# A change to a kernel

A Trainium2 kernel in Tile. Each change is traced through the code before it is run; then its result is given, and at the end why.

## The inputs

The reference program's inputs, by name, type and shape:

~~~text
x: float32 [1, 256, 256, 128]
L0_conv_mask: float32 [1, 256, 256]
L0_conv_ln_w: float32 [128]
L0_conv_ln_b: float32 [128]
L0_conv_w_tri: float32 [128, 4]
L0_conv_w_q: float32 [128, 128]
L0_conv_w_k: float32 [128, 128]
L0_conv_w_v: float32 [128, 128]
L0_conv_w_g: float32 [128, 128]
L0_conv_b_g: float32 [128]
L0_conv_w_o: float32 [128, 128]
L0_conv_b_o: float32 [128]
L1_conv_Wa1: float32 [128, 16]
L1_conv_ba1: float32 [16]
L1_conv_Wa2: float32 [128, 16]
L1_conv_ba2: float32 [16]
L1_conv_Wb1: float32 [128, 16]
L1_conv_bb1: float32 [16]
L1_conv_Wb2: float32 [128, 16]
L1_conv_bb2: float32 [16]
L1_conv_ln2_g: float32 [16]
L1_conv_ln2_b: float32 [16]
L1_conv_Wg: float32 [128, 128]
L1_conv_bg: float32 [128]
L1_conv_Wz: float32 [16, 128]
L1_conv_bz: float32 [128]
L2_conv_ln_in_w: float32 [128]
L2_conv_ln_in_b: float32 [128]
L2_conv_Wga: float32 [128, 128]
L2_conv_bga: float32 [128]
L2_conv_Wla: float32 [128, 128]
L2_conv_bla: float32 [128]
L2_conv_Wgb: float32 [128, 128]
L2_conv_bgb: float32 [128]
L2_conv_Wlb: float32 [128, 128]
L2_conv_blb: float32 [128]
L2_conv_ln_o_w: float32 [128]
L2_conv_ln_o_b: float32 [128]
L2_conv_Wgo: float32 [128, 128]
L2_conv_bgo: float32 [128]
L2_conv_Wlo: float32 [128, 128]
L2_conv_blo: float32 [128]
L3_conv_w1: float32 [1, 9, 128, 1]
L3_conv_b1: float32 [1]
L3_conv_w2: float32 [1, 9, 128, 128]
L3_conv_b2: float32 [128]
~~~

## The kernel

This version passes the check below. Parts that the changes do not touch are left out, as marked.

~~~python
from contextlib import ExitStack
from functools import partial
import concourse.bass as bass
import concourse.tile as tile
from concourse import mybir
from concourse.masks import make_identity
from concourse._compat import with_exitstack
F32 = mybir.dt.float32
AF = mybir.ActivationFunctionType
ALU = mybir.AluOpType
AX = mybir.AxisListType
DRAM = bass.MemoryType.DRAM
PSUM = bass.MemoryType.PSUM
P = 128
N = 256
D = 128
T = N * N
SC = 2048
NSC = T // SC
CK = 512
NH = 4
HC = 32
# ... lines 23 to 25 left out
TAPS = 9
@with_exitstack
def kernel_body(ctx: ExitStack, tc: tile.TileContext, a: dict, out: bass.AP):
# ... lines 29 to 31 left out
    dram = ctx.enter_context(tc.tile_pool(name="dram", bufs=1, space=DRAM))
    def rows(name, n):
        return dram.tile([n, T + PAD], F32, name=name)[:, 0:T]
    xT = rows("xT", D)
    triD = dram.tile([5, T], F32, name="triD")
    rsD = dram.tile([1, T], F32, name="rsD")
    mbD = dram.tile([N, N], F32, name="mbD")
    x1T = rows("x1T", D)
    abD = rows("abD", 32)
    znD = rows("znD", 16)
    x2T = rows("x2T", D)
    aD = dram.tile([P, D, 2 * N], F32, name="aD")
    bD = dram.tile([P, D, 2 * N], F32, name="bD")
    vrD = dram.tile([1, T], F32, name="vrD")
    rs2D = dram.tile([1, T], F32, name="rs2D")
    rkD = dram.tile([1, T], F32, name="rkD")
    kD = rows("kD", D)
    x3T = rows("x3T", D)
    NP = N + 8
# ... lines 51 to 55 left out
    eD = dram.tile([1, N * NP], F32, name="eD")
    const = ctx.enter_context(tc.tile_pool(name="const", bufs=1))
    ident = const.tile([P, P], F32, name="ident")
    make_identity(nc, ident)
    ones = const.tile([P, P], F32, name="ones")
# ... lines 61 to 75 stand in the diff
        nc.gpsimd.affine_select(
            out=gmat, in_=gmat, compare_op=ALU.is_ge, fill=0.0, base=base,
            pattern=[[-4 * sign, 32], [0, 4]], channel_multiplier=sign,
        )
    gmat = gmat.rearrange("p a b -> p (a b)")
    epst = const.tile([P, 1], F32, name="epst")
    nc.vector.memset(epst, EPS)
    def weight(name):
        src = a[name]
        t = const.tile([src.shape[0], src.shape[1]], F32, name=name + "_sb")
        nc.gpsimd.dma_start(t, src)
        return t
    def column(name):
        src = a[name]
        t = const.tile([src.shape[0], 1], F32, name=name + "_sb")
        nc.gpsimd.dma_start(t, src.unsqueeze(1))
# ... lines 92 to 96 left out
    for i, n in enumerate(("q", "k", "v", "g", "tri")):
# ... lines 98 to 102 left out
    for t, b, i in ((u1, ub1, "1"), (u2, ub2, "2")):
        for j, ab in enumerate("ab"):
            nc.gpsimd.dma_start(t[:, 16 * j : 16 * j + 16], a[f"L1_conv_W{ab}{i}"])
            for q in range(4):
                nc.gpsimd.dma_start(
                    b[32 * q + 16 * j : 32 * q + 16 * j + 16, :], a[f"L1_conv_b{ab}{i}"].unsqueeze(1)
                )
# ... lines 110 to 122 stand in the diff
    w2 = const.tile([P, 6, D], F32, name="w2")
    b2w = const.tile([P, 6], F32, name="b2w")
    for i, n in enumerate(W2):
        nc.gpsimd.dma_start(w2[:, i, :], a[f"L2_conv_W{n}"])
        nc.gpsimd.dma_start(b2w[:, i : i + 1], a[f"L2_conv_b{n}"].unsqueeze(1))
    sel = const.tile([P, 32], F32, name="sel")
    nc.vector.tensor_tensor(sel, ident[:, 0:32], ident[:, 32:64], ALU.add)
    nc.vector.tensor_tensor(sel, sel, ident[:, 64:96], ALU.add)
    nc.vector.tensor_tensor(sel, sel, ident[:, 96:128], ALU.add)
# ... lines 132 to 136 left out
    nc.gpsimd.dma_start(b1, a["L3_conv_b1"].unsqueeze(0).to_broadcast([P, 1]))
    w2c = const.tile([P, D], F32, name="w2c")
    nc.gpsimd.dma_start(w2c, a["L3_conv_w2"][0, 4])
    b2 = column("L3_conv_b2")
    fill = const.tile([TAPS, 2, 8], F32, name="fill")
    nc.vector.memset(fill[:, 0, :], 0.0)
# ... lines 143 to 150 stand in the diff
                nc.tensor.transpose(dst[:, u, t_ * P : (t_ + 1) * P], src[:, t_, u * P : (u + 1) * P], ident)
    def gn_part(stats, lo, hi, name):
        mv = const.tile([P, 2], F32, name=name)
        nc.vector.bn_aggr(mv, stats[:, lo:hi, :].rearrange("p n s -> p (n s)"))
        return mv
    def gn_merge(a, b, wa, name):
        mv = const.tile([P, 2], F32, name=name)
        d = const.tile([P, 2], F32, name=name + "_d")
        nc.vector.tensor_tensor(d[:, 0:1], a[:, 0:1], b[:, 0:1], ALU.subtract)
        nc.vector.scalar_tensor_tensor(mv[:, 0:1], d[:, 0:1], wa, b[:, 0:1], ALU.mult, ALU.add)
        nc.vector.scalar_tensor_tensor(d[:, 1:2], d[:, 0:1], wa * (1 - wa), d[:, 0:1], ALU.mult, ALU.mult)
# ... lines 162 to 171 stand in the diff
        ) as sb:
            pm = ps.tile([P, 1], F32, name=name + "_pm")
            nc.tensor.matmul(pm, lhsT=gmat, rhs=mv[:, 0:1], start=True, stop=True)
            mean = const.tile([P, 1], F32, name=name + "_mean")
            nc.vector.tensor_copy(mean, pm)
            d = sb.tile([P, 1], F32, name=name + "_d")
            nc.vector.tensor_sub(d, mv[:, 0:1], mean)
            nc.vector.scalar_tensor_tensor(d, d, d, mv[:, 1:2], ALU.mult, ALU.add)
            pv = ps.tile([P, 1], F32, name=name + "_pv")
            nc.tensor.matmul(pv, lhsT=gmat, rhs=d, start=True, stop=True)
            sd = sb.tile([P, 1], F32, name=name + "_sd")
            nc.scalar.activation(sd, pv, AF.Sqrt, bias=epst)
            rstd = const.tile([P, 1], F32, name=name + "_rstd")
            nc.vector.reciprocal(rstd, sd)
        return mean, rstd
    stats_pool = ctx.enter_context(tc.tile_pool(name="stats", bufs=2))
    def new_stats(name):
        return stats_pool.tile([P, T // CK, 6], F32, name=name, tag="gn_stats")
    stats0 = new_stats("stats0")
    layer0 = ExitStack()
    l0 = layer0.enter_context(tc.tile_pool(name="l0", bufs=1))
    mbT = l0.tile([P, 2, N], F32, name="mbT")
    wf = w0[:, : 4 * D]
    wt = l0.tile([P, 32], F32, name="wt")
    cqkg = l0.tile([P, 3], F32, name="cqkg")
# ... lines 197 to 203 stand in the diff
    RES = NSC // 2 + 2
    with tc.tile_pool(name="x0", bufs=1) as xres, tc.tile_pool(name="p0", bufs=3) as sb:
        held = {s: xres.tile([P, SC], F32, name=f"x0_{s}") for s in range(RES, NSC)}
        with tc.tile_pool(name="p0ps", bufs=3, space=PSUM) as ps, tc.tile_pool(
            name="f0ps", bufs=2, space=PSUM
        ) as fps, tc.tile_pool(name="f0", bufs=1) as wk, tc.manual_schedule():
            xts, loaded = {}, {}
            def load0(s):
                if s < NSC:
                    xts[s] = sb.tile([P, 2, 8, D], F32, name="p0_x", tag="xt")
                    nc.sync.dma_start(
                        xts[s], x_tok[s * SC : (s + 1) * SC, :].rearrange("(c p k) d -> p c k d", p=P, k=8)
                    )
            def folds():
                nc.vector.tensor_scalar(mk, mk, -1.0, INF, ALU.add, ALU.mult)
                nc.gpsimd.dma_start(mbD.rearrange("(t p) n -> p t n", p=P), mk)
                pt = fps.tile([P, 2, N], F32, name="f0_mk", tag="f0")
# ... lines 221 to 223 left out
                pq = fps.tile([P, 3], F32, name="f0_pq", tag="f0")
                for j, i in enumerate((0, 1, 3)):
# ... lines 226 to 234 left out
                pc = fps.tile([P, 4 * D], F32, name="f0_pc", tag="f0")
# ... lines 236 to 238 left out
                pc = fps.tile([P, NH], F32, name="f0_pc", tag="f0")
                nc.tensor.matmul(pc, lhsT=cen, rhs=w0[:, 4 * D :], start=True, stop=True)
                pv = fps.tile([P, D + NH], F32, name="f0_pv", tag="f0")
# ... lines 242 to 244 left out
                nc.vector.tensor_copy(cv, pv[:, :D].unsqueeze(1).to_broadcast([P, 4, D]))
                nc.vector.tensor_copy(ctri, pv[:, D:])
                pb = fps.tile([P, 1], F32, name="f1_z", tag="f0")
                nc.tensor.matmul(pb, lhsT=wz0, rhs=ln2b, start=True, stop=True)
# ... lines 249 to 258 stand in the diff
                        pb2[:, i : i + 1], lhsT=w2[:, i, :], rhs=lnib if i < 5 else lnob, start=True, stop=True
                    )
                yield
                nc.vector.tensor_tensor(b2w, b2w, pb2, ALU.add)
# ... lines 263 to 265 left out
                for lo, hi in ((0, 4), (4, 6)):
                    pc = fps.tile([P, (hi - lo) * D], F32, name="f0_pc2", tag="f0")
# ... lines 268 to 272 left out
                pb2 = fps.tile([P, TAPS + 1], F32, name="f0_ps", tag="f0")
# ... lines 274 to 279 left out
                nc.vector.scalar_tensor_tensor(kcol[:, 1:2], pk, -1.0, b2, ALU.mult, ALU.subtract)
# ... lines 281 to 286 left out
            for s in range(NSC):
                xt = xts.pop(s)
                xc = held[s] if s in held else sb.tile([P, SC], F32, name="p0_xc", tag="xs")
# ... lines 290 to 308 left out
                if s == NSC - 2:
                    mv_first = gn_part(stats0, 0, T // CK - 4, "gn0_a")
# ... lines 311 to 315 left out
        loaded = {s: loaded[s] for s in fresh}
        def fetch():
            if to_load:
                s = to_load.pop(0)
                loaded[s] = sb.tile([P, SC], F32, name="p1_xc", tag="xs")
# ... lines 321 to 325 left out
        for _ in range(5):
# ... lines 327 to 340 left out
        G = 4
# ... lines 342 to 355 left out
        with tc.tile_pool(name="p1", bufs=2) as wk_sb, tc.tile_pool(
            name="p1ps", bufs=4, space=PSUM
        ) as ps, tc.tile_pool(name="p1pe", bufs=1, space=PSUM) as psE:
            mw = wk_sb.tile([P, 32], F32, name="p1_mw", bufs=1)
            nc.vector.tensor_scalar(mw, wt, mneg, None, ALU.mult)
            pw = ps.tile([P, 32], F32, name="p1_pw", bufs=1)
# ... lines 362 to 364 left out
            with tc.manual_schedule():
                sums, late = [], []
                def store_pair(s, c, tr, queue):
                    queue.dma_start(triD[:, s * SC + c * CK : s * SC + (c + 1) * CK], tr[32 * c : 32 * c + 5, :])
                for i, s in enumerate(order):
                    xc = held[s] if s in held else loaded[s]
                    sq = sb.tile([P, SC], F32, name="p1_sq", tag="xt")
# ... lines 372 to 388 left out
                    for c in range(4):
                        store = partial(store_pair, s, c, tr)
                        if c == 3 or i == NSC - 2 and c == 2 or i == NSC - 1 and c > 0:
                            late.append(store)
                        else:
                            store(nc.gpsimd)
                    while len(sums) > (i < NSC - 1):
                        j, sq = sums.pop(0)
                        for c in range(4):
                            nc.tensor.matmul(
                                e2[32 * c : 32 * c + 32, :], lhsT=slide[:, 31 - j : 63 - j],
                                rhs=sq[:, c * CK : (c + 1) * CK], start=(j == order[0]), stop=(j == order[-1]),
# ... lines 401 to 406 left out
                nc.scalar.activation(rs0, rs0, AF.Square, bias=off[:, 4:5])
                nc.vector.tensor_tensor(rs0, e2, rs0, ALU.subtract)
                nc.vector.tensor_scalar(rs0, rs0, 0.0, None, ALU.max)
                nc.scalar.activation(rs0, rs0, AF.Sqrt, bias=epst)
                nc.vector.reciprocal(rs0, rs0)
    stats1 = new_stats("stats1")
    rzD = dram.tile([N // 4, 16, N], F32, name="rzD")
# ... lines 414 to 422 stand in the diff
        ) as psM, ExitStack() as by_hand:
            groups = {}
            rows = {}
            def load_x(g):
                x = sb.tile([P, GT], F32, name="p2_x", bufs=5)
                nc.sync.dma_start(x, xT[:, g * GT : (g + 1) * GT])
                groups[g] = dict(x=x)
            def load_rs(g):
                rs = sb.tile([P, GT], F32, name="p2_rs", bufs=1)
                nc.sync.dma_start(rs, rsD[:, g * GT : (g + 1) * GT].to_broadcast([P, GT]))
# ... lines 433 to 436 left out
            def centre(g):
                t = groups[g]
                t["xn"] = sb.tile([P, GT], F32, name="p2_xn")
                nc.scalar.activation(t["xn"], t["x"], AF.Identity, bias=mneg)
# ... lines 441 to 444 left out
            def tiles(g):
                t = groups[g]
                t["q"] = sb.tile([P, GT], F32, name="p2_q")
                t["k"] = sb.tile([P, GT], F32, name="p2_k")
                t["v"] = sb.tile([P, GT // P, D], F32, name="p2_v", bufs=3)
                t["g"] = sb.tile([P, GT], F32, name="p2_g", bufs=3)
                t["u"] = sb.tile([P, GT], F32, name="p2_u", bufs=3)
# ... lines 452 to 488 left out
            def bias(i, p):
# ... lines 490 to 494 left out
            def weigh(i):
                e, _ = rows[i]
# ... lines 497 to 501 left out
            def attend(i0):
                g, r0_ = divmod(i0, G)
                t = groups[g]
                t["o"] = psM.tile([P, 2, N], F32, name="p2_o", tag="p2_mm")
                for r in (r0_, r0_ + 1):
                    e, _ = rows[g * G + r]
                    for u in range(2):
                        for h in range(NH):
                            hp = slice(h * HC, (h + 1) * HC)
# ... lines 511 to 516 left out
                for r in (r0_, r0_ + 1):
                    _, es = rows.pop(g * G + r)
                    for h in range(NH):
                        hp = slice(h * HC, (h + 1) * HC)
                        nc.tensor.matmul(
                            t["z"][hp, :], lhsT=hot[:, r, :], rhs=es[:, h, :], start=(r == 0), stop=(r == G - 1)
                        )
            def gate(i0):
                g, r = divmod(i0, G)
                t = groups[g]
                rs_ = slice(r * N, (r + 2) * N)
                nc.vector.scalar_tensor_tensor(
                    t["u"][:, rs_], t["g"][:, rs_], 1.0, t["o"].rearrange("p r n -> p (r n)"), ALU.add, ALU.mult
                )
                if r == 0:
# ... lines 532 to 542 stand in the diff
                t["rb"] = rb
            def divide(g):
                t = groups[g]
                nc.gpsimd.tensor_tensor(t["u"], t["u"], t["rb"], ALU.mult)
            def output(g, c):
                t = groups[g]
                x1 = t["x"][:, c * CK : (c + 1) * CK]
                pd = psM.tile([P, CK], F32, name="p2_mm")
                nc.tensor.matmul(pd, lhsT=woh, rhs=t["u"][:, c * CK : (c + 1) * CK], start=True, stop=True)
                nc.vector.scalar_tensor_tensor(x1, pd, b_o, x1, ALU.add, ALU.add)
            def close(g, c):
# ... lines 554 to 560 stand in the diff
            tri = eb.tile([P, NH, 2, N], F32, name="tri", tag="p2_e")
            nc.sync.dma_start(
                tri.rearrange("p h t n -> p (h t) n"),
                triD[:NH, :].rearrange("h (t p n) -> p (h t) n", p=P, n=N),
# ... lines 565 to 571 left out
            rb = psS.tile([P, 2, CK], F32, name="p2i_rb", tag="p2_S")
            for c in range(2):
                nc.tensor.matmul(
                    rb[:, c, :], lhsT=sel[32 * c : 32 * c + 32, 0:1].to_broadcast([32, P]),
# ... lines 576 to 578 left out
            for w in range(2):
                for u in range(2):
                    nc.tensor.transpose(
                        pt[:, u, :].rearrange("p (s c w) -> p w c s", c=4, w=2)[:, w],
                        rs0[:, w * N + u * P : w * N + (u + 1) * P], ident,
                    )
            rsT = eb.tile([P, 2, N], F32, name="p2_rsT", tag="p2_es", bufs=5)
            nc.scalar.copy(rsT, pt)
            tiles(0)
            nc.vector.tensor_tensor(xn, xn, rb.rearrange("p c t -> p (c t)"), ALU.mult)
# ... lines 589 to 610 left out
            for j in range(2 * NG + 5):
                g, half = divmod(j, 2)
                now = j < 2 * NG
                back = 0 <= j - 2 < 2 * NG
                nxt = g + 1 if g + 1 < NG else None
# ... lines 616 to 634 left out
                if half == 1 and g + 2 < NG:
# ... lines 636 to 638 left out
                if now:
                    if j:
                        scores(2 * j)
                        bias(2 * j, 0)
                        bias(2 * j, 1)
# ... lines 644 to 649 left out
                if now:
                    weigh(2 * j)
                    scores(2 * j + 1)
                    bias(2 * j + 1, 0)
                if nxt:
                    project(nxt, "q", half)
                if out:
                    output(*out)
                if now:
                    bias(2 * j + 1, 1)
                if nxt:
                    project(nxt, "k", half)
                    project(nxt, "v", half)
                    project(nxt, "g", half)
                if out:
# ... lines 665 to 678 stand in the diff
        nc.vector.tensor_scalar(bad, pn, P - 0.5, None, ALU.is_lt)
        nc.vector.tensor_tensor(flag, bad[:, 0:1], bad[:, 1:2], ALU.max)
    again = nc.values_load(flag[0:1, 0:1], min_val=0, max_val=1)
    with tc.If(again > 0):
        general_attention(
            tc, dict(xT=xT, rsD=rsD, mbD=mbD, triD=triD, x1T=x1T),
# ... lines 685 to 692 stand in the diff
    vb2 = const.tile([P, 1], F32, name="vb2")
    wgf = const.tile([P, D], F32, name="wgf")
    bgf = const.tile([P, 1], F32, name="bgf")
    with tc.tile_pool(name="f1ps", bufs=1, space=PSUM) as ps:
        for w, wf_, ub, vb, n in ((u1, v1, ub1, vb1, "1"), (u2, v2, ub2, vb2, "2")):
            nc.vector.tensor_scalar(wf_, w, r1, None, ALU.mult)
            pb = ps.tile([P, 1], F32, name="f1_u" + n)
            for q in range(4):
                nc.tensor.matmul(pb[32 * q : 32 * q + 32, :], lhsT=wf_, rhs=m1, start=True, stop=True)
            nc.vector.tensor_tensor(vb, ub, pb, ALU.subtract)
        nc.vector.tensor_scalar(wgf, wg1, r1, None, ALU.mult)
# ... lines 704 to 836 stand in the diff
    nc.vector.tensor_scalar(slide2, slide, r2, None, ALU.mult)
    m2neg = const.tile([P, 1], F32, name="m2neg")
    nc.vector.tensor_scalar(m2neg, m2, -1.0, None, ALU.mult)
    mr2neg = const.tile([P, 1], F32, name="mr2neg")
    nc.vector.tensor_tensor(mr2neg, m2neg, r2, ALU.mult)
    off2 = const.tile([P, 1], F32, name="off2")
    with tc.tile_pool(name="f2", bufs=1) as sb, tc.tile_pool(name="f2ps", bufs=1, space=PSUM) as ps:
        po = ps.tile([P, 1], F32, name="f2_o")
# ... lines 845 to 847 left out
    def broadcast_rows(psX, rows, s, name, tag="x"):
        rb = [psX.tile([P, 2, CK], F32, name=name, tag=tag) for _ in range(2)]
        for c in range(4):
            nc.tensor.matmul(
                rb[c // 2][:, c % 2, :], lhsT=sel[32 * c : 32 * c + 32, s : s + 1].to_broadcast([32, P]),
                rhs=rows[32 * c : 32 * c + 32, :], start=True, stop=True,
            )
        return [t.rearrange("p c t -> p (c t)") for t in rb]
    rs2_scope = ExitStack()
    rs2_pool = rs2_scope.enter_context(tc.tile_pool(name="rs2", bufs=1))
    gates = {s: rs2_pool.tile([P, SC], F32, name=f"gate_{s}") for s in (NSC - 2, NSC - 1)}
    KB = 4
    BT = KB * SC
    with tc.tile_pool(name="p5", bufs=2) as sb, tc.tile_pool(name="p5psX", bufs=1, space=PSUM) as psX, tc.tile_pool(
        name="p5psM", bufs=3, space=PSUM
    ) as psM, tc.manual_schedule():
        xs, sqs, zns, vars_ = {}, {}, {}, {}
        def load5(s):
            if s < NSC:
                xs[s] = sb.tile([P, SC], F32, name="p5_x", bufs=7)
# ... lines 868 to 909 left out
        def spread5(s):
            if s < NSC:
                zns[s] = sb.tile([P, SC], F32, name="p5_zn", bufs=3)
# ... lines 913 to 934 left out
        zns[0] = sb.tile([P, SC], F32, name="p5_zn", bufs=3)
        for h, rb in enumerate(broadcast_rows(psM, var, 0, "p5_pm", tag="p5_pm")):
            hs = slice(h * H2, (h + 1) * H2)
            nc.vector.scalar_tensor_tensor(zns[0][:, hs], xs[0][:, hs], m2, rb, ALU.subtract, ALU.mult)
        del xs[0]
        for s in range(NSC):
            b, j = divmod(s, KB)
            load5(s + 7)
            ab = [sb.tile([P, SC], F32, name=n) for n in ("p5_a", "p5_b")]
            if j < 2:
                square5((b + 1) * KB + 2 * j)
            for h in range(2):
                hs = slice(h * H2, (h + 1) * H2)
                for i in range(2):
                    pg = product5(s, 2 * i, h)
# ... lines 950 to 979 left out
    z7_pool = rs2_scope.enter_context(tc.tile_pool(name="z7", bufs=2))
# ... lines 981 to 993 left out
    with tc.tile_pool(name="p6", bufs=3) as sb, tc.tile_pool(name="p6ps", bufs=3, space=PSUM) as ps:
        nc.vector.memset(k1, 0.0)
        nc.gpsimd.memset(k2, 0.0)
        with tc.manual_schedule():
            quads = {}
            def load6(q):
                if q < D // 4:
                    A = sb.tile([P, 4, 2 * N], F32, name="p6_A")
                    nc.sync.dma_start(A, aD[:, 4 * q : 4 * q + 4, :])
                    B = sb.tile([P, 4, 2 * N], F32, name="p6_B")
# ... lines 1004 to 1009 left out
            at = turn6(0)
            for c in range(D):
# ... lines 1012 to 1014 left out
                nxt = turn6(c + 1) if c + 1 < D else None
                pz = tri_multiply(nc, ps, at, quads[q][1], c % 4).rearrange("p t n -> p (t n)")
                at = nxt
                nc.scalar.copy(K[:, c % 4, :], pz)
                sq = sb.tile([P, 2 * N], F32, name="p6_sq")
# ... lines 1020 to 1030 left out
    with tc.tile_pool(name="p7", bufs=2) as sb, tc.tile_pool(name="p7psX", bufs=2, space=PSUM) as psX, tc.tile_pool(
        name="p7psM", bufs=2, space=PSUM
    ) as psM, tc.manual_schedule():
        ks, zns, gts = {}, {}, dict(gates)
# ... lines 1035 to 1039 left out
        def normalise_k(s):
            if s < NSC:
                rb = broadcast_rows(psX, rk, s, "p7_rk")
                for h in range(2):
                    hs = slice(h * H2, (h + 1) * H2)
                    nc.vector.tensor_tensor(ks[s][:, hs], rb[h], ks[s][:, hs], ALU.mult)
        def normalise_z(s):
            if s < NSC and s not in gates:
                rb = broadcast_rows(psX, rs2, s, "p7_rz")
                zns[s] = z7_pool.tile([P, SC], F32, name="p7_zn")
                for h in range(2):
                    hs = slice(h * H2, (h + 1) * H2)
# ... lines 1052 to 1060 left out
        def gate7(s, h):
            if s < NSC and s not in gates:
                if h == 0:
                    gts[s] = sb.tile([P, SC], F32, name="p7_g", bufs=5)
# ... lines 1065 to 1080 left out
        nc.scalar.activation(k2, k2, AF.Sqrt, bias=epst, scale=1.0 / D)
# ... lines 1082 to 1098 left out
        for s in range(NSC):
# ... lines 1100 to 1102 left out
            for h in range(2):
                hs = slice(h * H2, (h + 1) * H2)
# ... lines 1105 to 1136 left out
    with tc.tile_pool(name="f3ps", bufs=1, space=PSUM) as ps:
# ... lines 1138 to 1142 left out
    R = 8
# ... lines 1144 to 1147 left out
    BW = NP // 8
    LEAD = 6
    with tc.tile_pool(name="p9", bufs=2) as sb, tc.tile_pool(name="p9psM", bufs=2, space=PSUM) as psM, tc.tile_pool(
        name="p9psX", bufs=2, space=PSUM
    ) as psX, tc.manual_schedule():
        x3r = x3T.rearrange("d (h w) -> d h w", w=N)
        xs, zs, pbs, qs, blocks = {}, {}, {}, {}, {}
# ... lines 1155 to 1175 left out
        def load_taps(St, row, up, width, at, lo=0):
# ... lines 1177 to 1378 left out
def general_attention(tc, d, w, dram, stats1):
    nc = tc.nc
    G = 4
    GT = G * N
    qscale = 1.0 / float(HC) ** 0.5
    statD = dram.tile([N // G, P, 12], F32, name="statD")
    with tc.tile_pool(name="gac", bufs=1) as cs, tc.tile_pool(name="ga", bufs=1) as sb, tc.tile_pool(
        name="gae", bufs=2
    ) as eb, tc.tile_pool(name="gaS", bufs=2, space=PSUM) as psS, tc.tile_pool(
        name="gaT", bufs=2, space=PSUM
    ) as psT, tc.tile_pool(name="gaM", bufs=2, space=PSUM) as psM:
# ... lines 1390 to 1493 left out
def tri_turn(nc, ps, sb, A, c, ident, evacuate):
    Ac = A[:, c, :].rearrange("p (t k u) -> p t u k", t=2, u=2)
    pa = ps.tile([P, 2, N], F32, name="tp_a")
    for u in range(2):
        for t in range(2):
            nc.tensor.transpose(pa[:, u, t * P : (t + 1) * P], Ac[:, t, u, :], ident)
    at = sb.tile([P, 2, N], F32, name="tp_at")
    evacuate(at, pa)
    return at
def tri_multiply(nc, ps, at, B, c):
    Bc = B[:, c, :].rearrange("p (u n) -> p u n", u=2)
    pz = ps.tile([P, 2, N], F32, name="tp_z")
    for t in range(2):
        for u in range(2):
            nc.tensor.matmul(
                pz[:, t, :], lhsT=at[:, u, t * P : (t + 1) * P], rhs=Bc[:, u, :], start=(u == 0), stop=(u == 1)
            )
    return pz
# ... lines 1512 to 1521 left out
def kernel(**inputs):
# ... lines 1523 to 1536 left out
    for i, (shape, dtype) in enumerate(_OUTS):
        dt = _mybir.dt.from_np(_np.dtype(dtype))
        outs.append(nc.dram_tensor(f"out_{i}_dram", shape, dt, kind="ExternalOutput").ap())
# ... lines 1540 to 1543 left out
~~~

## The check

Each version is built for the chip and then run in the instruction-level simulator with its race detector on. The run must end, and the outputs must be finite and agree with the reference within bounds. A version can fail by a data race, a semaphore race, a deadlock, NaN or inf, wrong values, a read of memory that it has not written, or a refusal by the build. The simulator fills memory that was never written with NaN and refuses most reads of bytes that still belong to an earlier tile. Tile gives a tile its slot at its first write; tiles of one tag take their slots in the order in which the code first writes them, while other ready work may be reordered; a deadlock over slots is found when the kernel is built.

## Change 1, to the kernel above

~~~diff
--- before.py
+++ after.py
@@ -61,15 +61,15 @@
     nc.gpsimd.memset(ones, 1.0)
     cen = const.tile([P, P], F32, name="f0_c")
     nc.vector.tensor_scalar(cen, ident, -1.0 / D, None, ALU.add)
-    cen4 = const.tile([P, 4, 32], F32, name="f1_c")
-    nc.vector.memset(cen4, -1.0 / 16)
-    for q in range(4):
-        for sign, base in ((1, -32 * q), (-1, 32 * q + 31)):
-            nc.gpsimd.affine_select(
-                out=cen4[:, q, :], in_=cen4[:, q, :], compare_op=ALU.is_ge, fill=0.0, base=base,
-                pattern=[[0, 32]], channel_multiplier=sign,
-            )
-    nc.vector.tensor_tensor(cen4.rearrange("p q c -> p (q c)"), cen4.rearrange("p q c -> p (q c)"), ident, ALU.add)
+    cen16 = const.tile([P, 8, 16], F32, name="f1_c")
+    nc.gpsimd.memset(cen16, -1.0 / 16)
+    for sign, base in ((1, 0), (-1, 15)):
+        nc.gpsimd.affine_select(
+            out=cen16, in_=cen16, compare_op=ALU.is_ge, fill=0.0, base=base,
+            pattern=[[-16 * sign, 8], [0, 16]], channel_multiplier=sign,
+        )
+    cen16 = cen16.rearrange("p q c -> p (q c)")
+    nc.vector.tensor_tensor(cen16, cen16, ident, ALU.add)
     gmat = const.tile([P, 32, 4], F32, name="gmat")
     nc.gpsimd.memset(gmat, 0.25)
     for sign, base in ((1, 0), (-1, 3)):
@@ -110,13 +110,12 @@
     wg1, bg1 = weight("L1_conv_Wg"), column("L1_conv_bg")
     wz0, bz0 = weight("L1_conv_Wz"), column("L1_conv_bz")
     ln2b = column("L1_conv_ln2_b")
-    wz4 = const.tile([P, D], F32, name="wz4")
+    wz4 = const.tile([P, 2, D], F32, name="wz4")
     nc.vector.memset(wz4, 0.0)
     g4 = const.tile([P, 1], F32, name="g4")
-    nc.vector.memset(g4, 0.0)
-    for q in range(4):
-        nc.gpsimd.dma_start(wz4[32 * q : 32 * q + 16, :], a["L1_conv_Wz"])
-        nc.gpsimd.dma_start(g4[32 * q : 32 * q + 16, :], a["L1_conv_ln2_g"].unsqueeze(1))
+    for q in range(8):
+        nc.gpsimd.dma_start(wz4[16 * q : 16 * q + 16, q % 2, :], a["L1_conv_Wz"])
+        nc.gpsimd.dma_start(g4[16 * q : 16 * q + 16, :], a["L1_conv_ln2_g"].unsqueeze(1))
     lniw, lnib = column("L2_conv_ln_in_w"), column("L2_conv_ln_in_b")
     lnow, lnob = column("L2_conv_ln_o_w"), column("L2_conv_ln_o_b")
     W2 = ("ga", "la", "gb", "lb", "go", "lo")
@@ -143,8 +142,6 @@
     nc.vector.memset(fill[:, 1, :], -1e30)
     wsum = const.tile([P, TAPS], F32, name="wsum")
     kcol = const.tile([P, 3], F32, name="kcol")
-    def store_groups(queue, dst, s, src):
-        queue.dma_start(dst[:, s * SC : (s + 1) * SC].rearrange("c (q t) -> q c t", q=4), src)
     def turn(dst, src):
         for u in range(2):
             for t_ in range(2):
@@ -162,10 +159,6 @@
         nc.vector.scalar_tensor_tensor(d[:, 1:2], a[:, 1:2], wa, d[:, 1:2], ALU.mult, ALU.add)
         nc.vector.scalar_tensor_tensor(mv[:, 1:2], b[:, 1:2], 1 - wa, d[:, 1:2], ALU.mult, ALU.add)
         return mv
-    def gn_finish(stats, name):
-        mv = const.tile([P, 2], F32, name=name + "_mv")
-        nc.vector.bn_aggr(mv, stats.rearrange("p n s -> p (n s)"))
-        return gn_groups(mv, name)
     def gn_groups(mv, name):
         with tc.tile_pool(name=name + "_ps", bufs=1, space=PSUM) as ps, tc.tile_pool(
             name=name + "_sb", bufs=1
@@ -197,7 +190,6 @@
     cv = l0.tile([P, 4, D], F32, name="cv")
     ctri = l0.tile([P, NH], F32, name="ctri")
     bz = const.tile([P, 1], F32, name="bz")
-    wzc = const.tile([P, D], F32, name="wzc")
     slide = const.tile([P, 63], F32, name="slide")
     nc.vector.memset(slide, 0.0)
     nc.vector.memset(slide[:, 31:32], 1.0 / D)
@@ -249,10 +241,10 @@
                 nc.vector.tensor_scalar(wz4, wz4, g4, None, ALU.mult)
                 yield
                 nc.vector.tensor_add(bz, pb, bz0)
-                pw = fps.tile([P, D], F32, name="f1_w", tag="f0")
-                nc.tensor.matmul(pw, lhsT=cen4.rearrange("p q c -> p (q c)"), rhs=wz4, start=True, stop=True)
+                pw = fps.tile([P, 2, D], F32, name="f1_w", tag="f0")
+                nc.tensor.matmul(pw, lhsT=cen16, rhs=wz4, start=True, stop=True)
                 yield
-                nc.vector.tensor_copy(wzc, pw)
+                nc.vector.tensor_copy(wz4, pw)
                 pb2 = fps.tile([P, 6], F32, name="f0_pb2", tag="f0")
                 for i in range(6):
                     nc.tensor.matmul(
@@ -414,9 +406,9 @@
     NG = N // G
     GT = G * N
     qscale = 1.0 / float(HC) ** 0.5
-    with tc.tile_pool(name="p2c", bufs=1) as cs:
+    with tc.tile_pool(name="p2e", bufs=6) as eb, tc.tile_pool(name="p2c", bufs=1) as cs:
         triT = cs.tile([P, NH, 2, N], F32, name="triT")
-        with tc.tile_pool(name="p2", bufs=2) as sb, tc.tile_pool(name="p2e", bufs=6) as eb, tc.tile_pool(
+        with tc.tile_pool(name="p2", bufs=2) as sb, tc.tile_pool(
             name="p2S", bufs=2, space=PSUM
         ) as psS, tc.tile_pool(name="p2z", bufs=1, space=PSUM) as psZ, tc.tile_pool(
             name="p2M", bufs=3, space=PSUM
@@ -532,11 +524,12 @@
                     return
                 rz = sb.tile([P, N], F32, name="p2_rz")
                 nc.vector.reciprocal(rz, t["z"])
+                queue = nc.sync if g < NG - 1 else nc.scalar
                 for h in range(NH):
-                    nc.sync.dma_start(rzD[g, h * G : (h + 1) * G, :], rz[h * HC : h * HC + G, :])
+                    queue.dma_start(rzD[g, h * G : (h + 1) * G, :], rz[h * HC : h * HC + G, :])
                 rb = sb.tile([P, GT], F32, name="p2_rb")
                 for h in range(NH):
-                    nc.sync.dma_start(
+                    queue.dma_start(
                         rb[h * HC : (h + 1) * HC, :],
                         rzD[g, h * G : (h + 1) * G, :].rearrange("r n -> (r n)").unsqueeze(0).to_broadcast([HC, GT]),
                     )
@@ -554,7 +547,8 @@
                 x1 = groups[g]["x"]
                 nc.vector.bn_stats(stats1[:, g * 2 + c, :], x1[:, c * CK : (c + 1) * CK])
                 if c == 1:
-                    nc.sync.dma_start(x1T[:, g * GT : (g + 1) * GT], x1)
+                    queue = nc.sync if g < NG - 2 else nc.scalar
+                    queue.dma_start(x1T[:, g * GT : (g + 1) * GT], x1)
                     del groups[g]
             by_hand.enter_context(tc.manual_schedule())
             load_x(0)
@@ -665,14 +659,28 @@
                     close(*out)
                 if half == 0 and 0 <= g - 2 < NG:
                     divide(g - 2)
+                if j == 2 * NG + 2:
+                    mv_first = gn_part(stats1, 0, 2 * NG - 2, "gn1_a")
                 if half == 1 and g + 2 < NG:
                     prepare(g + 2)
+    order1 = [
+        2 * b + h for b0 in range(NSC // 2) if b0 % 8 < 4 for b in (b0, b0 + 4) for h in range(2)
+    ]
+    KEEP, MORE, FIRST = 10, 5, 8
+    x1_scope = ExitStack()
+    x1_pool = x1_scope.enter_context(tc.tile_pool(name="x1", bufs=KEEP))
+    xs = {}
+    def load1(i, pool):
+        s = order1[i]
+        xs[s] = pool.tile([P, SC], F32, name=f"x1_{s}", tag="x1")
+        nc.sync.dma_start(xs[s], x1T[:, s * SC : (s + 1) * SC])
+    for i in range(FIRST):
+        load1(i, x1_pool)
+    mv1 = gn_merge(mv_first, gn_part(stats1, 2 * NG - 2, 2 * NG, "gn1_b"), 1.0 - 1.0 / NG, "gn1_mv")
     flag = const.tile([P, 1], mybir.dt.int32, name="flag")
     with tc.tile_pool(name="chk", bufs=1) as sb, tc.tile_pool(name="chkps", bufs=1, space=PSUM) as ps:
-        mv = sb.tile([P, 2], F32, name="chk_mv")
-        nc.vector.bn_aggr(mv, stats1.rearrange("p n s -> p (n s)"))
         ok = sb.tile([P, 2], F32, name="chk_ok")
-        nc.vector.tensor_scalar(ok, mv, 0.0, 0.0, ALU.mult, ALU.is_equal)
+        nc.vector.tensor_scalar(ok, mv1, 0.0, 0.0, ALU.mult, ALU.is_equal)
         pn = ps.tile([P, 2], F32, name="chk_n")
         nc.tensor.matmul(pn, lhsT=ones, rhs=ok, start=True, stop=True)
         bad = sb.tile([P, 2], F32, name="chk_bad")
@@ -685,8 +693,10 @@
             dict(wf=wf, wo=wo, b_g=b_g, b_o=b_o, cqkg=cqkg, cv=cv, ctri=ctri, toff=toff, mneg=mneg, ident=ident),
             dram, stats1,
         )
-    layer0.close()
-    m1, r1 = gn_finish(stats1, "gn1")
+        nc.vector.bn_aggr(mv1, stats1.rearrange("p n s -> p (n s)"))
+        for s in order1[:FIRST]:
+            nc.sync.dma_start(xs[s], x1T[:, s * SC : (s + 1) * SC])
+    m1, r1 = gn_groups(mv1, "gn1")
     v1 = const.tile([P, 32], F32, name="v1")
     v2 = const.tile([P, 32], F32, name="v2")
     vb1 = const.tile([P, 1], F32, name="vb1")
@@ -704,133 +714,213 @@
         pb = ps.tile([P, 1], F32, name="f1_g")
         nc.tensor.matmul(pb, lhsT=wgf, rhs=m1, start=True, stop=True)
         nc.vector.tensor_tensor(bgf, bg1, pb, ALU.subtract)
-    stats2 = new_stats("stats2")
-    R1 = 8
-    with tc.tile_pool(name="x1", bufs=1) as xres, tc.tile_pool(name="xs1", bufs=3) as xsb:
-        held = {s: xres.tile([P, SC], F32, name=f"x1_{s}") for s in range(0, NSC, NSC // R1)}
-        with tc.tile_pool(name="p3", bufs=3) as sb, tc.tile_pool(name="p3ps", bufs=3, space=PSUM) as ps:
-            for s in range(NSC):
-                ss = slice(s * SC, (s + 1) * SC)
-                xt = held[s] if s in held else xsb.tile([P, SC], F32, name="p3_x", tag="xs")
-                nc.sync.dma_start(xt, x1T[:, ss])
+    c1neg = const.tile([P, 1], F32, name="c1neg")
+    nc.vector.tensor_scalar(c1neg, mv1[:, 0:1], -1.0, None, ALU.mult)
+    usum = const.tile([P, 2 * NSC], F32, name="usum")
+    qsum = const.tile([P, NSC], F32, name="qsum")
+    with x1_scope, tc.tile_pool(name="xs1", bufs=MORE) as xs_pool:
+        with tc.tile_pool(name="p3", bufs=3) as sb, tc.tile_pool(
+            name="p3ps", bufs=3, space=PSUM
+        ) as ps, tc.manual_schedule():
+            halves, done = [], []
+            def close3():
+                s, s1 = halves.pop(0)
+                ab = sb.tile([P, CK], F32, name="p3_ab", bufs=5)
+                nc.scalar.activation(ab, s1, AF.Sigmoid)
+                done.append((s, ab))
+            def store3():
+                s, ab = done.pop(0)
+                nc.sync.dma_start(
+                    abD[:, s * SC : (s + 1) * SC].rearrange("c (q t) -> c q t", q=4),
+                    ab.rearrange("(q c) t -> c q t", q=4),
+                )
+            for i in range(FIRST, KEEP + MORE):
+                load1(i, x1_pool if i < KEEP else xs_pool)
+            for i, s in enumerate(order1):
                 p1 = ps.tile([P, CK], F32, name="p3_1")
                 p2 = ps.tile([P, CK], F32, name="p3_2")
                 for pp, w in ((p1, v1), (p2, v2)):
                     for c in range(4):
                         nc.tensor.matmul(
-                            pp[32 * c : 32 * c + 32, :], lhsT=w, rhs=xt[:, c * CK : (c + 1) * CK],
+                            pp[32 * c : 32 * c + 32, :], lhsT=w, rhs=xs[s][:, c * CK : (c + 1) * CK],
                             start=True, stop=True,
                         )
+                if i >= KEEP and i + MORE < NSC:
+                    load1(i + MORE, xs_pool)
+                if len(done) > 1:
+                    store3()
                 s1 = sb.tile([P, CK], F32, name="p3_s1")
                 nc.scalar.activation(s1, p1, AF.Identity, bias=vb1)
                 nc.vector.scalar_tensor_tensor(s1, p2, vb2, s1, ALU.add, ALU.mult)
-                ab = sb.tile([P, CK], F32, name="p3_ab", bufs=10)
-                nc.scalar.activation(ab, s1, AF.Sigmoid)
-                store_groups(nc.gpsimd, abD, s, ab)
-        loaded = {}
-        def fetch1(pool, tag, bufs):
-            for s in range(NSC):
-                if s not in held and s not in loaded:
-                    loaded[s] = pool.tile([P, SC], F32, name="p4_x", tag=tag, bufs=bufs)
-                    nc.sync.dma_start(loaded[s], x1T[:, s * SC : (s + 1) * SC])
-                    return
-        with tc.tile_pool(name="z", bufs=1) as zb, tc.tile_pool(name="zs", bufs=2) as sb, tc.tile_pool(
-            name="zps", bufs=2, space=PSUM
-        ) as ps:
-            Z = zb.tile([P, 16, 2 * N], F32, name="Z")
-            s1 = zb.tile([P, 2 * N], F32, name="z_s1")
-            s2 = zb.tile([P, 2 * N], F32, name="z_s2")
-            base = zb.tile([P, 2 * N], F32, name="z_base")
-            for q in range(4):
-                A = sb.tile([P, 4, 2 * N], F32, name="z_A")
-                nc.sync.dma_start(A, abD[4 * q : 4 * q + 4, :].rearrange("c (p t) -> p c t", p=P))
-                B = sb.tile([P, 4, 2 * N], F32, name="z_B")
-                nc.sync.dma_start(B, abD[16 + 4 * q : 20 + 4 * q, :].rearrange("c (p t) -> p c t", p=P))
-                for c in range(4):
-                    at = tri_turn(nc, ps, sb, A, c, ident, nc.scalar.copy)
-                    pz = tri_multiply(nc, ps, at, B, c).rearrange("p t n -> p (t n)")
-                    k = 4 * q + c
+                halves.append((s, s1))
+                if i:
+                    close3()
+            close3()
+            while done:
+                store3()
+        with tc.tile_pool(name="zc", bufs=1) as zc:
+            s1 = zc.tile([P, 2 * N], F32, name="z_s1")
+            spread = zc.tile([P, 4, P], F32, name="spread")
+            for b in range(4):
+                for h in range(2):
+                    nc.gpsimd.tensor_copy(
+                        spread[:, b, :].rearrange("p (c h k) -> p h c k", c=4, h=2)[:, h],
+                        sel[:, 8 * b + 4 * h : 8 * b + 4 * h + 4].unsqueeze(2).to_broadcast([P, 4, 16]),
+                    )
+            with tc.tile_pool(name="z", bufs=2) as sb, tc.tile_pool(
+                name="zps", bufs=3, space=PSUM
+            ) as ps, tc.manual_schedule():
+                s2 = sb.tile([P, 2 * N], F32, name="z_s2", bufs=1)
+                base = sb.tile([P, 2 * N], F32, name="z_base", bufs=1)
+                AB, stores = {}, []
+                def load_z(g):
+                    if g < 8:
+                        AB[g] = [sb.tile([P, 2, 2 * N], F32, name=n, bufs=3) for n in ("z_A", "z_B")]
+                        for j, tile_ in enumerate(AB[g]):
+                            nc.sync.dma_start(
+                                tile_, abD[16 * j + 2 * g : 16 * j + 2 * g + 2, :].rearrange("c (p t) -> p c t", p=P)
+                            )
+                def turn_z(k):
+                    if k < 16:
+                        return tri_turn(nc, ps, sb, AB[k // 2][0], k % 2, ident, nc.scalar.copy)
+                for g in range(3):
+                    load_z(g)
+                at = turn_z(0)
+                for k in range(16):
+                    if k and k % 2 == 0:
+                        load_z(k // 2 + 2)
+                    nxt = turn_z(k + 1)
+                    pz = tri_multiply(nc, ps, at, AB[k // 2][1], k % 2).rearrange("p t n -> p (t n)")
+                    at = nxt
+                    Z = sb.tile([P, 2 * N], F32, name="z_z", bufs=4)
                     if k == 0:
                         nc.vector.tensor_copy(base, pz)
-                        nc.vector.memset(Z[:, 0, :], 0.0)
-                        continue
-                    nc.vector.tensor_tensor(Z[:, k, :], pz, base, ALU.subtract)
-                    sq = sb.tile([P, 2 * N], F32, name="z_sq", bufs=3)
-                    nc.scalar.activation(sq, Z[:, k, :], AF.Square)
-                    if k == 1:
-                        nc.gpsimd.tensor_copy(s1, Z[:, k, :])
-                        nc.gpsimd.tensor_copy(s2, sq)
+                        nc.vector.memset(Z, 0.0)
                     else:
-                        nc.gpsimd.tensor_tensor(s1, s1, Z[:, k, :], ALU.add)
-                        nc.gpsimd.tensor_tensor(s2, s2, sq, ALU.add)
-            for i in range(3):
-                fetch1(xsb, "xs", 3)
-            nc.vector.scalar_tensor_tensor(s1, s1, -1.0 / 16, s1, ALU.mult, ALU.mult)
-            nc.vector.tensor_tensor(s2, s2, s1, ALU.add)
-            nc.vector.tensor_scalar(s2, s2, 0.0, None, ALU.max)
-            nc.scalar.activation(s2, s2, AF.Sqrt, bias=epst, scale=1.0 / 16)
-            nc.vector.reciprocal(s1, s2)
-            for q in range(4):
-                zq = Z[:, 4 * q : 4 * q + 4, :]
-                nc.vector.tensor_tensor(zq, zq, s1.unsqueeze(1).to_broadcast([P, 4, 2 * N]), ALU.mult)
-                nc.sync.dma_start(
-                    znD[4 * q : 4 * q + 4, :].rearrange("c (p t) -> p c t", p=P),
-                    zq,
-                )
-        with tc.tile_pool(name="p4", bufs=2) as sb, tc.tile_pool(name="p4psg", bufs=2, space=PSUM) as psg, tc.tile_pool(
-            name="p4psz", bufs=2, space=PSUM
-        ) as psz, tc.manual_schedule():
-            zns = {}
-            def fetch_zn(b):
-                zns[b] = sb.tile([P, 4, CK], F32, name="p4_zn", bufs=3)
-                for c in range(4):
-                    nc.sync.dma_start(
-                        zns[b][32 * c : 32 * c + 16, :, :],
-                        znD[:, b * 4 * SC : (b + 1) * 4 * SC].rearrange("k (s c t) -> c k s t", c=4, t=CK)[c],
+                        nc.vector.tensor_tensor(Z, pz, base, ALU.subtract)
+                        sq = s2 if k == 1 else sb.tile([P, 2 * N], F32, name="z_sq", bufs=3)
+                        nc.scalar.activation(sq, Z, AF.Square)
+                        if k == 1:
+                            nc.vector.tensor_copy(s1, Z)
+                        else:
+                            nc.vector.tensor_tensor(s1, s1, Z, ALU.add)
+                            (nc.vector if k == 15 else nc.gpsimd).tensor_tensor(s2, s2, sq, ALU.add)
+                    stores.append((k, Z))
+                    if len(stores) > 1 or k == 15:
+                        for k_, Z_ in stores if k == 15 else stores[:1]:
+                            nc.sync.dma_start(znD[k_].rearrange("(p t) -> p t", p=P), Z_)
+                        stores = stores[1:]
+                    if k % 2 == 1 and KEEP + k // 2 < KEEP + MORE:
+                        load1(KEEP + k // 2, xs_pool)
+                nc.vector.scalar_tensor_tensor(s1, s1, -1.0 / 16, s1, ALU.mult, ALU.mult)
+                nc.vector.tensor_tensor(s2, s2, s1, ALU.add)
+                nc.vector.tensor_scalar(s2, s2, 0.0, None, ALU.max)
+                nc.scalar.activation(s2, s2, AF.Sqrt, bias=epst, scale=1.0 / 16)
+                nc.vector.reciprocal(s1, s2)
+            with tc.tile_pool(name="p4", bufs=3) as sb, tc.tile_pool(
+                name="p4psg", bufs=2, space=PSUM
+            ) as psg, tc.tile_pool(name="p4psz", bufs=2, space=PSUM) as psz, tc.manual_schedule():
+                zs, gts, sums = {}, {}, []
+                junk = sb.tile([P, SC], F32, name="p4_junk", bufs=1)
+                by_dve = (5, 11, 17, 23, 29, NSC - 1)
+                def fetch_z(i):
+                    if i < NSC:
+                        zs[i] = sb.tile([P, 2, CK], F32, name="p4_z")
+                        for m in range(2):
+                            for h in range(2):
+                                nc.sync.dma_start(
+                                    zs[i][:, m, :].rearrange("(c h k) t -> h k c t", c=4, h=2)[h],
+                                    znD.rearrange("k (s c t) -> s k c t", c=4, t=CK)[order1[i + 2 * m + h]],
+                                )
+                def scale_z(i):
+                    if i < NSC:
+                        rb = psg.tile([P, 2, CK], F32, name="p4_rb", tag="p4_pg")
+                        for m in range(2):
+                            b = order1[i] // 2 + 4 * m
+                            q = slice(32 * (b // 4), 32 * (b // 4) + 32)
+                            nc.tensor.matmul(
+                                rb[:, m, :], lhsT=spread[q, b % 4, :], rhs=s1[q, :], start=True, stop=True
+                            )
+                        nc.vector.tensor_tensor(zs[i], zs[i], rb, ALU.mult)
+                def gate4(i):
+                    if i < NSC:
+                        xt = xs[order1[i]]
+                        gts[i] = sb.tile([P, SC], F32, name="p4_g", bufs=4)
+                        for h in range(2):
+                            pg = psg.tile([P, 2, CK], F32, name="p4_pg")
+                            for c in range(2):
+                                k = 2 * h + c
+                                nc.tensor.matmul(
+                                    pg[:, c, :], lhsT=wgf, rhs=xt[:, k * CK : (k + 1) * CK], start=True, stop=True
+                                )
+                            nc.scalar.activation(
+                                gts[i][:, h * 2 * CK : (h + 1) * 2 * CK], pg.rearrange("p c t -> p (c t)"),
+                                AF.Sigmoid, bias=bgf,
+                            )
+                def sum4():
+                    i = sums.pop(0)
+                    nc.scalar.activation(
+                        junk, xs[order1[i]], AF.Square, bias=c1neg, accum_out=qsum[:, i : i + 1]
                     )
-            def finish(s, x2):
-                for c in range(4):
-                    nc.vector.bn_stats(stats2[:, s * 4 + c, :], x2[:, c * CK : (c + 1) * CK])
-                nc.sync.dma_start(x2T[:, s * SC : (s + 1) * SC], x2)
-            pending = []
-            for b in range(2):
-                fetch_zn(b)
-            for _ in range(4):
-                fetch1(sb, "xs2", 4)
-            for s in range(NSC):
-                if s % 4 == 1 and s // 4 + 2 < NSC // 4:
-                    fetch_zn(s // 4 + 2)
-                xt = held[s] if s in held else loaded[s]
-                gt = sb.tile([P, SC], F32, name="p4_g", bufs=3)
-                for h in range(2):
-                    pg = psg.tile([P, 2, CK], F32, name="p4_pg")
-                    for c in range(2):
-                        k = 2 * h + c
+                LEAD = 2
+                fetch_z(0)
+                fetch_z(4)
+                for i in range(LEAD + 1):
+                    gate4(i)
+                scale_z(0)
+                for i, s in enumerate(order1):
+                    xt = xs[s]
+                    if i:
+                        gate4(i + LEAD)
+                    if i % 4 == 0:
+                        fetch_z(i + 8)
+                    if i % 4 == 2:
+                        scale_z(i + 2)
+                    half, z = s % 2, zs[i - i % 4]
+                    pz = [psz.tile([P, 2, CK], F32, name="p4_pz") for _ in range(2)]
+                    for c in range(4):
+                        q = slice(32 * c, 32 * c + 32)
                         nc.tensor.matmul(
-                            pg[:, c, :], lhsT=wgf, rhs=xt[:, k * CK : (k + 1) * CK], start=True, stop=True
+                            pz[c // 2][:, c % 2, :], lhsT=wz4[q, half, :], rhs=z[q, (i // 2) % 2, :],
+                            start=True, stop=True,
                         )
-                    nc.scalar.activation(
-                        gt[:, h * 2 * CK : (h + 1) * 2 * CK], pg.rearrange("p c t -> p (c t)"), AF.Sigmoid, bias=bgf
-                    )
-                pz = [psz.tile([P, 2, CK], F32, name="p4_pz") for _ in range(2)]
-                for c in range(4):
-                    nc.tensor.matmul(
-                        pz[c // 2][:, c % 2, :], lhsT=wzc[32 * c : 32 * c + 16, :],
-                        rhs=zns[s // 4][32 * c : 32 * c + 16, s % 4, :], start=True, stop=True,
-                    )
-                for h in range(2):
-                    gh = gt[:, h * 2 * CK : (h + 1) * 2 * CK]
-                    nc.vector.scalar_tensor_tensor(
-                        gh, pz[h].rearrange("p c t -> p (c t)"), bz, gh, ALU.add, ALU.mult
-                    )
-                nc.gpsimd.tensor_tensor(xt, xt, gt, ALU.add)
-                pending.append((s, xt))
-                if len(pending) > 1:
-                    finish(*pending.pop(0))
-                    if s > 1 and s - 2 not in held:
-                        fetch1(*((xsb, "xs", 3) if len(loaded) % 7 < 3 else (sb, "xs2", 4)))
-            finish(*pending.pop(0))
-    m2, r2 = gn_finish(stats2, "gn2")
+                    gt = gts.pop(i)
+                    for h in range(2):
+                        hs = slice(h * 2 * CK, (h + 1) * 2 * CK)
+                        pzh = pz[h].rearrange("p c t -> p (c t)")
+                        nc.vector.scalar_tensor_tensor(
+                            pzh if i in by_dve else gt[:, hs], pzh, bz, gt[:, hs], ALU.add, ALU.mult,
+                            accum_out=usum[:, 2 * i + h : 2 * i + h + 1],
+                        )
+                    if i in by_dve:
+                        for h in range(2):
+                            hs = slice(h * 2 * CK, (h + 1) * 2 * CK)
+                            nc.vector.tensor_tensor(
+                                xt[:, hs], pz[h].rearrange("p c t -> p (c t)"), xt[:, hs], ALU.add
+                            )
+                    else:
+                        nc.gpsimd.tensor_tensor(xt, xt, gt, ALU.add)
+                    sums.append(i)
+                    if len(sums) > 1:
+                        sum4()
+                    if i:
+                        s_ = order1[i - 1]
+                        nc.sync.dma_start(x2T[:, s_ * SC : (s_ + 1) * SC], xs[s_])
+                    j = i - 3 + KEEP + MORE
+                    if i > 2 and j < NSC:
+                        load1(j, x1_pool if j < 2 * KEEP + MORE else xs_pool)
+                sum4()
+                nc.sync.dma_start(x2T[:, s * SC : (s + 1) * SC], xt)
+    layer0.close()
+    mv2 = const.tile([P, 2], F32, name="gn2_mv")
+    d2 = const.tile([P, 2], F32, name="gn2_d2")
+    nc.vector.tensor_reduce(d2[:, 0:1], usum, AX.X, ALU.add)
+    nc.vector.tensor_scalar(d2[:, 0:1], d2[:, 0:1], 1.0 / T, None, ALU.mult)
+    nc.vector.tensor_reduce(d2[:, 1:2], qsum, AX.X, ALU.add)
+    nc.vector.tensor_tensor(mv2[:, 0:1], mv1[:, 0:1], d2[:, 0:1], ALU.add)
+    nc.vector.tensor_tensor(mv2[:, 1:2], d2[:, 0:1], d2[:, 0:1], ALU.mult)
+    nc.vector.scalar_tensor_tensor(mv2[:, 1:2], d2[:, 1:2], 1.0 / T, mv2[:, 1:2], ALU.mult, ALU.subtract)
+    m2, r2 = gn_groups(mv2, "gn2")
     wf2 = const.tile([P, 5, D], F32, name="wf2")
     nc.vector.tensor_scalar(wf2, w2[:, 0:5, :], r2, None, ALU.mult)
     slide2 = const.tile([P, 63], F32, name="slide2")
~~~

### Trace

1. The diff, hunk by hunk.
   - `cen16` [P,8,16] replaces `cen4`: 16-row blocks.
   - `wz4` becomes [P,2,D]; `g4` is filled by eight DMAs of 16 rows.
   - `store_groups`, `gn_finish` and `wzc` are removed; `pw` becomes [P,2,D], copied back into `wz4`.
   - Pool `p2e` moves outside `p2c`; the last group's DMAs move to `nc.scalar`.
   - `gn_part(stats1, 0, 2*NG-2)` at `j == 2*NG + 2`; `order1`, pool `x1` (10 slots) and eight early loads.
   - `mv1` comes from `gn_merge`; the `If` branch recomputes it and reloads.
   - p3, z and p4 are rewritten with tag `x1` in two pools (`x1_pool` 10, `xs_pool` 5), under `manual_schedule`.
   - `usum` and `qsum` replace `stats2`; `mv2` is built from them.

2. Is `cen16` right? The selects keep p - 16q >= 0 and 15 - p + 16q >= 0, so block q keeps rows 16q..16q+15. Adding `ident` gives I - 1/16 per block. The matmul streams 2*128 = 256 fp32 columns, 1 KiB, inside one 2 KiB bank. `g4` rows 0..127 are all written by 8 DMAs of 16, which covers the lost memset. `wz4` is zeroed first, and row block q fills half `q % 2`; the other half stays zero through the block-diagonal product.

3. Does the p4 layout match? `zs[i][:, m, :]` row 32c+16h+k holds channel k of block `order1[i+2*m+h]`. The product reads `wz4[q, half, :]`, with half = s % 2, and `z[q, (i // 2) % 2, :]`. For i = 0..3, `order1` is 0, 1, 8, 9, giving half 0,1,0,1 and m 0,0,1,1. These agree, and the rows of the other half meet zeros.

4. `scale_z` for i = 0: b is 0 for m=0 and 4 for m=1, so q is rows 0..31 and 32..63 with b % 4 = 0. `s1` has partition p covering 512 tokens, so block s has partitions 4s..4s+3, and the pair (2b, 2b+1) has 8b..8b+7. Within rows 32*(b//4), columns 8(b%4)+4h+c select them. `spread[:, b, :]` copies `sel[:, 8*b+4*h : ...+4]` into c, h, k order, so the shapes agree.

5. First statistics. stats1 entries 0..125 are needed at `j == 2*NG + 2` = 130. The loop runs to j = 132. If the last chunk 127 closes at j = 132, chunk 125 closes at 130, just before this line in program order. The lines that set `out` are left out, so the lag itself is not confirmed. The weights 1 - 1/64 and 1/64 match 126 and 2 chunks.

6. SBUF in p4: `x1` 10*8 = 80 KiB, `xs1` 5*8 = 40, `p4_g` 4*8 = 32, `p4_z` 3*4 = 12, junk 8, `s1` 2 and `spread` 2 make 176 KiB, with `l0`, stats and constants on top. Several of those declarations are left out, so the total cannot be formed. PSUM is two pools of two 4 KiB tiles, 16 KiB, exactly the eight banks.

7. DMA views. `ab.rearrange("(q c) t -> c q t", q=4)` and the `fetch_z` destination `"(c h k) t -> h k c t"` step 32 partitions in a later dimension. The Trainium skill's DMA page says such a side builds and runs but mis-addresses on the chip, with an exemption for a destination walked through a DGE shape register. Whether the simulator reproduces this is not printed, so it stays a possible second fault, met only at run time.

8. Slots in p3. Loads 0..9 go to `x1_pool`, 10..14 to `xs_pool`. At i = 10 the matmuls of tile 10 are written, then `load1(15, xs_pool)` takes its slot. The last trip is i = 26, load 31. At the end `xs_pool` holds 27..31, each last read by its own p3 matmuls. These reuses follow the readers in program order.

9. Slots in z. At odd k, `load1(KEEP + k // 2, xs_pool)` runs for k = 1, 3, 5, 7, 9 and loads 10..14 again into the five slots of 27..31. Their readers are all in p3, earlier. `z_A` and `z_B` have 3 buffers each: `load_z(3)` at k = 2 follows the last use of group 0 at k = 1. `z_z` has 4 buffers and its store trails by one trip. No cycle arises.

10. Slots in p4: `j = i - 3 + KEEP + MORE` = i + 12. At i = 3, j = 15 goes to `x1_pool`, whose tile 0 had its square and its x2T store at i = 1. At i = 12, j = 24 takes the slot of tile 9. That is ten loads, 15..24, and the slots freed match.

11. At i = 13, j = 25 fails `j < 2 * KEEP + MORE` (25), so it goes to `xs_pool` and takes tile 10's slot, finished at i = 11. Through i = 17, j = 29 takes tile 14's slot. Now all five `xs_pool` slots hold 25..29.

12. At i = 18, j = 30 < 32, again `xs_pool`. The slot just freed in sequence is tile 15's, and that is in `x1_pool`. Does any `xs_pool` slot come free? Tile 25 is first read by `gate4(i + LEAD)` at i = 23, and its store `nc.sync.dma_start(x2T[...], xs[s_])` is written at i = 26. So the load of 30 waits for a release that requires a store written eight trips later.

13. Could that store go ahead? Both use `nc.sync`. The block is opened with `tc.manual_schedule()`, so order is taken as written, and sync then holds the load of 30 in front of every later x2T store. Tile 25's release needs its own store behind that load, which closes the cycle. If `manual_schedule` let other ready work pass, load 30 would merely be late, since tile 30 is first read at i = 28. The name and the hand-ordered loads argue against that. The two pools' 10 + 5 slots used twice cover 30 blocks, while NSC is 32.

14. The rest. `gts` has 4 buffers: `gate4(4)` at i = 2 reuses tile 0, last read at i = 0. `p4_z` with 3: `fetch_z(12)` at i = 4 follows the uses of group 0 at i = 3. `accum_out` columns 2i+h cover all 64 of `usum`, and `qsum` all 32. The variance algebra, E[(x2-c1)^2] less the squared mean shift, holds.

15. Weighing. The slot cycle at i = 18 is certain if the written order is kept, and it is met at build, ahead of any run-time effect of step 7. The forecast is a deadlock over the `x1` tag of `xs_pool`.

Verdict before the run: it deadlocks (chance of passing: 14 in 100).

### Result

The version deadlocked.

~~~text
DeadlockException: Deadlock detected!
Tile x1_30_15779 (needed by I-15780, InstDMACopy from kernel.py::676) is waiting for a slot of tag 'x1' of pool 'xs1' (bufs=5); all of that tag's slots are held by x1_21_15655, x1_22_15730, x1_23_15753, x1_28_15681, x1_29_15703.
Tile p4_pz_15966 (needed by I-15968, InstMatmult from kernel.py::883) is waiting for a slot of tag 'p4_pz' (without tag= or offset=, a tile's tag is its name) of pool 'p4psz' (bufs=2); all of that tag's slots are held by p4_pz_15946, p4_pz_15947.
If the tiles on a line above must be live at the same time, raise bufs= for their tag or give some of them another tag.
  line 1630, in kernel: with _tile.TileContext(nc) as tc:
~~~

## Trying a fix

Step 12 found this fault. In the message x1_30 is index 30 of `order1`; x1_21, x1_28, x1_29, x1_22 and x1_23 are indices 25 to 29, filling the five slots of `xs1`. The repair must send indices 30 and 31 to `x1_pool`.

~~~diff
--- before.py
+++ after.py
@@ -909,5 +909,5 @@
                     j = i - 3 + KEEP + MORE
                     if i > 2 and j < NSC:
-                        load1(j, x1_pool if j < 2 * KEEP + MORE else xs_pool)
+                        load1(j, x1_pool if j % (KEEP + MORE) < KEEP else xs_pool)
                 sum4()
                 nc.sync.dma_start(x2T[:, s * SC : (s + 1) * SC], xt)
~~~

Indices 15 to 24 and 25 to 29 keep their pools. Indices 30 and 31, with remainders 0 and 1, now take the slots of tiles 15 and 16 in `x1_pool`; their x2T stores are written at i = 16 and 17, before the loads at i = 18 and 19. No space is added. The p4_pz wait should vanish as a consequence of the first. The remaining risk is a fault hidden until run time, chiefly the DMA views of step 7. Chance of passing: 82 in 100.

The patched version was refused by the build.

~~~text
ValueError: I-14411: the build refuses the DMA traced at kernel.py:733. Dim 1 of its source access pattern on p3_ab_14384, [[512, 32], [16384, 4], [1, 512]] ([step, count] in elements), steps 32 partitions, but only dim 0's step may select partitions of SB. Step partitions in dim 0 only: reorder the other side of the copy instead, or issue one DMA for each step of dim 1.
  line 1632, in kernel: r = _run(nc, [arrays], core_ids=[0])
~~~

### A second try, on top of the first

The build no longer reports a deadlock, so the first fault is gone and the one named in step 7 now shows. In `store3`, `ab.rearrange("(q c) t -> c q t", q=4)` makes c the leading dim of the SBUF source, 32 single-partition steps of 512 elements, and q the next, four steps of 16384 = 32 * 512. Only dim 0 may select partitions. The view belongs on the DRAM side, as the removed `store_groups` had it, with `ab` in its own order. The same slip stands in `fetch_z`: `"(c h k) t -> h k c t"` leaves k leading and steps c by 32 partitions in dim 1 of the destination. There the tokens of each c need their own DMA into rows 32c + 16h to 32c + 16h + 15, sourced from column block c of that block in `znD`.

~~~diff
--- before.py
+++ after.py
@@ -732,6 +732,6 @@
                 s, ab = done.pop(0)
                 nc.sync.dma_start(
-                    abD[:, s * SC : (s + 1) * SC].rearrange("c (q t) -> c q t", q=4),
-                    ab.rearrange("(q c) t -> c q t", q=4),
+                    abD[:, s * SC : (s + 1) * SC].rearrange("c (q t) -> q c t", q=4),
+                    ab,
                 )
             for i in range(FIRST, KEEP + MORE):
@@ -829,8 +829,9 @@
                         for m in range(2):
                             for h in range(2):
-                                nc.sync.dma_start(
-                                    zs[i][:, m, :].rearrange("(c h k) t -> h k c t", c=4, h=2)[h],
-                                    znD.rearrange("k (s c t) -> s k c t", c=4, t=CK)[order1[i + 2 * m + h]],
-                                )
+                                for c in range(4):
+                                    nc.sync.dma_start(
+                                        zs[i][32 * c + 16 * h : 32 * c + 16 * h + 16, m, :],
+                                        znD.rearrange("k (s c t) -> s c k t", c=4, t=CK)[order1[i + 2 * m + h], c],
+                                    )
                 def scale_z(i):
                     if i < NSC:
~~~

Both SBUF sides now select partitions in dim 0 alone. The store pairs row 32q + c of `ab` with channel c, token group q, the form the passing kernel used. Each fetch becomes 16 DMAs of 16 rows, which together write all 128 partitions of both halves of the tile, so no unwritten row reaches a product. No buffer is added and the slots are unchanged. The risk left is a numeric or race fault seen only once the simulator runs. Chance of passing: 82 in 100.

The patched version passed the check.

The passing run confirms both hunks together; neither call of `rearrange` was tested alone, and the patched version was not run on a chip. The patch cures both faults: loads 30 and 31 take finished slots, and the SBUF sides step partitions in dim 0 only. It gives up the combined fetch, four DMAs per tile becoming sixteen. The first try says that indices 30 and 31 must go to `x1_pool`, but that is one repair of several: load 30 written after tile 25's store at i = 26, and load 31 after tile 26's store at i = 27, would also break the cycle, since tiles 30 and 31 are first read at i = 28 and 29. The `znD` layout is another place where the fetch could be mended.

## Why change 1 failed

A load in a manual schedule must take a slot whose final user is not queued behind it. The rule comes from the code and the deadlock message. The removed p4 loop kept to this: `len(loaded) % 7 < 3` wrapped over 3 + 4 slots at each load of the loop, and each `fetch1` call in it came after `finish` had written a store.

The second fault was hidden because the build stopped at the deadlock. On the SBUF side of a DMA, only dim 0 may step partitions; later dims step inside one partition's row. The second message states this for the build, and the Trainium skill's page "DMA: Bandwidth & Descriptors" gives it for the chip, where such a copy addresses unrelated bytes; it exempts a destination walked through a DGE shape register. Before the change `store_groups` passed `src` whole and regrouped the DRAM side, and `fetch_zn` wrote one block of 16 rows for each c.

On a chip. The build stops while the instructions are being ordered, so no program exists and nothing reaches a chip.

The trace in hindsight. The forecast was right. Step 12 decided it, with j = 30 at i = 18 and the store eight trips later; step 13 closed the cycle on `nc.sync`. The result settles step 13's doubt for the queue that matters: no store on `nc.sync` passed the load. Other queues did go on, for the message has the load at I-15780 and a matmul waiting at I-15968, in a later trip. Step 7 found the second fault but put it at run time; the build refused it at `store3`. Another slip, harmless: step 1 has "the last group's DMAs move to `nc.scalar`", but the `x1T` store uses `g < NG - 2`, so it moves for the last two groups. Steps 5 and 6 rested on left-out lines; the patched version kept those parts and passed, so the lag and the space are good enough for the check.

To carry over. When tiles of one rotation are split over two pools by an index test, run the last wrap as well: no load may take a slot whose release waits behind the load itself, as it does when a reader is a store written later on the load's own queue in a manual schedule. Then read the SBUF side of each DMA: a view that steps partitions past dim 0 is a fault of its own.
